# A change to a kernel

A Trainium2 kernel in raw Bass. Each change is traced through the code before it is run; then its result is given, and at the end why.

## The inputs

The reference program's inputs, by name, type and shape:

~~~text
dense_ctx: float32 [512, 16]
ids: int32 [512, 39]
tbl_0: float32 [1250, 16]
tbl_1: float32 [1000, 16]
tbl_2: float32 [125000, 16]
tbl_3: float32 [1250, 16]
tbl_4: float32 [1250, 16]
tbl_5: float32 [125000, 16]
tbl_6: float32 [125000, 16]
tbl_7: float32 [125000, 16]
tbl_8: float32 [125000, 16]
tbl_9: float32 [1250, 16]
tbl_10: float32 [1250, 16]
tbl_11: float32 [12500, 16]
tbl_12: float32 [12500, 16]
tbl_13: float32 [1000, 16]
tbl_14: float32 [1000, 16]
tbl_15: float32 [12500, 16]
tbl_16: float32 [1250, 16]
tbl_17: float32 [1250, 16]
tbl_18: float32 [12500, 16]
tbl_19: float32 [12500, 16]
tbl_20: float32 [12500, 16]
tbl_21: float32 [1250, 16]
tbl_22: float32 [12500, 16]
tbl_23: float32 [125000, 16]
tbl_24: float32 [125000, 16]
tbl_25: float32 [1250, 16]
tbl_26: float32 [125000, 16]
tbl_27: float32 [1250, 16]
tbl_28: float32 [12500, 16]
tbl_29: float32 [1000, 16]
tbl_30: float32 [125000, 16]
tbl_31: float32 [125000, 16]
tbl_32: float32 [12500, 16]
tbl_33: float32 [1000, 16]
tbl_34: float32 [125000, 16]
tbl_35: float32 [1000, 16]
tbl_36: float32 [1250, 16]
tbl_37: float32 [1250, 16]
tbl_38: float32 [12500, 16]
W_top1: float32 [272, 512]
b_top1: float32 [512]
W_top2: float32 [512, 256]
b_top2: float32 [256]
W_top3: float32 [256, 1]
L0_rec_w0: float32 [39, 39, 128]
L0_rec_w1: float32 [39, 64, 128]
L0_rec_w2: float32 [39, 64, 128]
L0_rec_b0: float32 [128]
L0_rec_b1: float32 [128]
L0_rec_b2: float32 [128]
~~~

## The kernel

This version passes the check below.

~~~python
import numpy as np
import concourse.bass as bass
from concourse import mybir
from contextlib import ExitStack
B, F, D = 512, 39, 16
SIZES = [1250, 1000, 125000, 1250, 1250, 125000, 125000, 125000, 125000, 1250, 1250, 12500, 12500,
         1000, 1000, 12500, 1250, 1250, 12500, 12500, 12500, 1250, 12500, 125000, 125000, 1250,
         125000, 1250, 12500, 1000, 125000, 125000, 12500, 1000, 125000, 1000, 1250, 1250, 12500]
S, HALF = 128, 64
BC = 32
N = BC * D
C = B // BC
GR, GB = 3, 11
PITCH = GR * GB * D
GP = GR * F
assert GR * GB >= BC
T1 = -(-F // 2)
COPIES = 3
ROWS = COPIES * F
assert HALF - 1 + 2 * T1 - 1 < ROWS
T0 = 7
ANCHORS = [(0, F, 0), (F, HALF - F, F - 2 * T0), (HALF, 19, 6), (HALF + 19, 45, 32)]
def field_of(p, t):
    return (p % HALF + p // HALF * T1 + t) % F
def anchor_of(p):
    first, _, row = next(a for a in reversed(ANCHORS) if a[0] <= p)
    return (row + p - first) % F
def pairs_of_layer0():
    found = {}
    for t in range(T0):
        for p in range(S):
            pair = frozenset((anchor_of(p), field_of(p, t)))
            found.setdefault(pair, (p, t))
    assert len(found) == F * (F + 1) // 2
    return found
PARTS = [(0, 4), (4, 8), (8, 14), (14, T1)]
def part_of(t):
    return next(q for q, (first, end) in enumerate(PARTS) if first <= t < end)
DENSE = 16
H1, H2 = 512, 256
WHOLE, LOW_DVE, LOW_POOL = "whole", "low part by VectorE", "low part by GpSimd"
STACKED = "whole, its second tile split and stacked"
LETTER = {"w": WHOLE, "d": LOW_DVE, "p": LOW_POOL, "h": STACKED}
KINDS = {1: "wpwpwppddh", 0: "wdww", 2: "wpwpwwpdph"}
def groups_of(layer, tiles, partitions):
    found, t = [], 0
    for letter in KINDS[layer]:
        n = min(2, tiles - t)
        found.append((layer, t, n, partitions[t:t + n], LETTER[letter]))
        t += n
    assert t == tiles
    return found
L1_GROUPS = groups_of(1, T1, [S] * (T1 - 1) + [HALF])
L0_GROUPS = groups_of(0, T0, [S] * T0)
L2_GROUPS = groups_of(2, T1, [S] * (T1 - 1) + [HALF])
BODY = L1_GROUPS + L0_GROUPS + L2_GROUPS
N1, N0 = len(L1_GROUPS), len(L0_GROUPS)
LAYER0 = range(N1, N1 + N0)
SPLIT = [i for i, g in enumerate(BODY) if g[4] in (LOW_DVE, LOW_POOL)]
STACKS = [i for i, g in enumerate(BODY) if g[4] == STACKED]
RING = 8
PART_RING = 3
TURN = -(-len(BODY) // RING) * RING
PART_TURN = -(-len(SPLIT) // PART_RING) * PART_RING
WHOLES = [i for i, g in enumerate(BODY) if g[4] in (WHOLE, STACKED)]
WEIGHT_ORDER = [*LAYER0, *range(N1), *range(N1 + N0, len(BODY))]
GATHERS_BY = [0, 2, 4, 6, 8, 9, 10, 11]
FIRST_GATHERS = next(n for n, upto in enumerate(GATHERS_BY) if upto)
PAIRED = [0,2]
assert all(i % 2 == 0 and BODY[i][:1] == BODY[i + 1][:1] and BODY[i][3] == BODY[i + 1][3] for i in PAIRED)
LOW_LAG = 2
COUNTED = {
    "all": lambda g: True,
    "split": lambda g: g[4] in (LOW_DVE, LOW_POOL),
    "stacked": lambda g: g[4] == STACKED,
    LOW_DVE: lambda g: g[4] == LOW_DVE,
    LOW_POOL: lambda g: g[4] == LOW_POOL,
}
def count(what, c, index):
    counts = COUNTED[what]
    in_layer0 = sum(counts(BODY[i]) for i in LAYER0)
    here = sum(counts(g) for g in BODY[:index + 1])
    if isinstance(c, int) and c == -1:
        return here - sum(counts(g) for g in L1_GROUPS)
    if isinstance(c, int) and c == C - 1 and index >= N1 + N0:
        here -= in_layer0
    return c * sum(counts(g) for g in BODY) + (in_layer0 + here)
def before_in_slot(c, position, ring, turn, members):
    back = 0
    while True:
        position -= ring
        if position < 0:
            position, back = position + turn, back + 1
        if position >= len(members):
            continue
        index = members[position]
        if isinstance(c, int):
            if c - back < -1:
                return None
            if c - back == -1 and index not in LAYER0:
                continue
            if c - back == C - 1 and index in LAYER0:
                continue
        return c - back, index
def dlrm_cin_kernel(nc, ids, base, tables, dense, w0a, w0b, b0, bx0, w1, b1, bx1, w2, b2,
                    wt1, bt1, wt2, bt2, wt3, out):
    fp32, fp32r, i32 = mybir.dt.float32, mybir.dt.float32r, mybir.dt.int32
    ALU, ACT, AX = mybir.AluOpType, mybir.ActivationFunctionType, mybir.AxisListType
    RELU = ACT.Relu
    ctx = ExitStack()
    with ctx:
        def sb(name, shape, dt=fp32):
            return ctx.enter_context(nc.sbuf_tensor(name, shape, dt))
        def bank(name):
            return ctx.enter_context(nc.psum_tensor(name, [128, N], fp32))
        def sem(name):
            return ctx.enter_context(nc.semaphore(name))
        x0_rows = nc.dram_tensor("x0_rows", [C, ROWS, PITCH], fp32, kind="Internal")
        ids_sb = sb("ids_sb", [GP, C * GB], i32)
        base_sb = sb("base_sb", [GP, 1], i32)
        rows_sb = sb("rows_sb", [GP, GB], i32)
        gathered = sb("gathered", [GP, GB * D])
        x0_same = sb("x0_same", [128, 2, N])
        x0_rep = sb("x0_rep", [128, 2 * T1, PITCH])
        products = sb("products", [128, RING, 2, N])
        high = sb("high", [128, PART_RING, 2, N], fp32r)
        low = sb("low", [128, PART_RING, 2, N], fp32r)
        stacks = sb("stacks", [128, len(STACKS), N], fp32r)
        w_whole = sb("w_whole", [128, len(WHOLES), 2, S])
        w_stack_high = sb("w_stack_high", [128, len(STACKS), S], fp32r)
        w_stack_low = sb("w_stack_low", [HALF, len(STACKS), S], fp32r)
        w_high = sb("w_high", [128, len(SPLIT), 2, S], fp32r)
        w_low = sb("w_low", [128, len(SPLIT), 2, S], fp32r)
        b0_sb, bx0_sb = sb("b0_sb", [128, 1]), sb("bx0_sb", [128, 1])
        b1_sb, bx1_sb = sb("b1_sb", [128, 1]), sb("bx1_sb", [128, 1])
        b2_sb = sb("b2_sb", [128, 1])
        direct01 = sb("direct01", [128, N])
        direct2 = sb("direct2", [128, N])
        logit01 = sb("logit01", [128, B])
        logit2 = sb("logit2", [128, B])
        bt1_sb = sb("bt1_sb", [128, H1 // 128])
        bt2_sb = sb("bt2_sb", [128, H2 // 128])
        def staged(first, p, tiles):
            flat = x0_rep[0:p, T1:2 * T1, :].rearrange("p t n -> p (t n)")
            return flat[:, first * S:(first + tiles) * S].rearrange("p (t s) -> p t s", s=S)
        w0a_sb, w0b_sb, w0_sb = staged(0, S, T0), staged(T0, S, T0), staged(2 * T0, S, T0)
        w1_sb, w2_sb = staged(3 * T0, 128, T1), staged(3 * T0 + T1, 128, T1)
        w_sb = [w0_sb, w1_sb, w2_sb]
        wt1_sb = x0_rep[:, 0:2, 0:H1]
        wt1d_sb = x0_rep[0:DENSE, 2, 0:H1]
        dense_sb = x0_rep[0:DENSE, 3, 0:B]
        wt2_sb = x0_rep[:, 4:8, 0:H2]
        wt3_sb = x0_rep[:, 8, 0:H2 // 128]
        early_dense = products[0:DENSE, RING - 1, 0, :]
        early_wt1d = products[0:DENSE, RING - 1, 1, :]
        assert all(i % RING != RING - 1 for i in LAYER0)
        hidden1 = products[:, 0:2, :, :].rearrange("p a b n -> p (a b) n")
        hidden2 = products[:, 2, :, :]
        y_sb = products[0:1, 3, 0, :]
        z = [bank("z0"), bank("z1"), bank("z2")]
        xk = [bank("xk0"), bank("xk1")]
        spare = [bank("spare0"), bank("spare1"), bank("spare2")]
        EARLY = len(spare)
        z_hidden1 = [spare[0], spare[1], spare[2], z[0]]
        z_hidden2 = [z[1], xk[0]]
        z_y = xk[1]
        ids_loaded = sem("ids_loaded")
        rows_made = sem("rows_made")
        gather_done = sem("gather_done")
        x0_written = sem("x0_written")
        w0_loaded = sem("w0_loaded")
        w0_added = sem("w0_added")
        w1_loaded = sem("w1_loaded")
        w2_loaded = sem("w2_loaded")
        w_rounded = sem("w_rounded")
        w_copied = sem("w_copied")
        biases_loaded = sem("biases_loaded")
        early_loaded = sem("early_loaded")
        top_loaded = sem("top_loaded")
        same_loaded = sem("same_loaded")
        rep_loaded = [sem(f"rep_loaded{q}") for q in range(len(PARTS))]
        made = sem("made")
        rounded = sem("rounded")
        low_by = {LOW_DVE: sem("low_by_dve"), LOW_POOL: sem("low_by_pool")}
        stack_rounded, stack_low = sem("stack_rounded"), sem("stack_low")
        w_stack_rounded, w_stack_made = sem("w_stack_rounded"), sem("w_stack_made")
        used = sem("used")
        xk0_ready, xk1_ready = sem("xk0_ready"), sem("xk1_ready")
        direct0_ready, direct1_ready = sem("direct0_ready"), sem("direct1_ready")
        direct2_ready = sem("direct2_ready")
        logit01_ready, logit2_ready = sem("logit01_ready"), sem("logit2_ready")
        hidden1_done, hidden1_ready = sem("hidden1_done"), sem("hidden1_ready")
        hidden2_done, hidden2_ready = sem("hidden2_done"), sem("hidden2_ready")
        y_done, y_ready = sem("y_done"), sem("y_ready")
        stored = sem("stored")
        def part_slot(index):
            return SPLIT.index(index) % PART_RING
        def wait_slot(engine, c, index):
            before = before_in_slot(c, index, RING, TURN, range(len(BODY)))
            if before:
                kind = BODY[before[1]][4]
                if kind in low_by:
                    engine.wait_ge(low_by[kind], count(kind, *before))
                else:
                    engine.wait_ge(used, count("all", *before))
        def wait_part_slot(engine, c, index):
            before = before_in_slot(c, SPLIT.index(index), PART_RING, PART_TURN, SPLIT)
            if before:
                engine.wait_ge(used, count("all", *before))
        def low_part(engine, ops, c, index):
            _, _, n, (p, *_), kind = BODY[index]
            wait_part_slot(engine, c, index)
            engine.wait_ge(rounded, count("split", c, index))
            slot = part_slot(index)
            ops.tensor_tensor(low[0:p, slot, 0:n, :], products[0:p, index % RING, 0:n, :],
                              high[0:p, slot, 0:n, :].bitcast(fp32), ALU.subtract).then_inc(low_by[kind], 1)
        block = ctx.enter_context(nc.Block())
        @block.sync
        def _(sp):
            def write_x0(c):
                dst = x0_rows[bass.ds(c, 1), 0:1, :]
                dst = bass.AP(dst.tensor, dst.offset, [[GB * D, GP], [F * PITCH, COPIES], [1, GB * D]])
                src = gathered[:, :].unsqueeze(1).broadcast_to([GP, COPIES, GB * D])
                sp.wait_ge(gather_done, 16 * GB * (c + 1))
                sp.dma_start(dst, src).then_inc(x0_written, 16)
            def load_same(c, half):
                sp.wait_ge(x0_written, 16 * (c + 1))
                for p, n, row in ANCHORS:
                    src = x0_rows[bass.ds(c, 1), row:row + 1, 0:N]
                    src = bass.AP(src.tensor, src.offset, [[PITCH, n], [1, N]])
                    sp.dma_start(x0_same[p:p + n, half, :], src).then_inc(same_loaded, 16)
            def load_replicated(c, half, q):
                first, end = PARTS[q]
                for e in range(2):
                    src = x0_rows[bass.ds(c, 1), T1 * e + first:T1 * e + first + 1, :]
                    src = bass.AP(src.tensor, src.offset, [[PITCH, HALF], [1, (end - first) * PITCH]])
                    dst = x0_rep[e * HALF:(e + 1) * HALF, half * T1 + first:half * T1 + end, :]
                    sp.dma_start(dst.rearrange("p t n -> p (t n)"), src).then_inc(rep_loaded[q], 16)
            sp.dma_start(ids_sb[:, :], ids).then_inc(ids_loaded, 16)
            sp.dma_start(base_sb[:, :], base).then_inc(ids_loaded, 16)
            sp.dma_start(w0a_sb, w0a).then_inc(w0_loaded, 16)
            sp.dma_start(w0b_sb, w0b).then_inc(w0_loaded, 16)
            write_x0(0)
            load_same(0, 0)
            for q in range(len(PARTS)):
                load_replicated(0, 0, q)
            write_x0(1)
            sp.wait_ge(same_loaded, 16 * len(ANCHORS))
            load_same(1, 1)
            sp.wait_ge(w_copied, len(BODY))
            sp.wait_ge(w_stack_made, len(STACKS))
            for q in range(len(PARTS)):
                sp.wait_ge(rep_loaded[q], 32)
                load_replicated(1, 1, q)
            sp.wait_ge(made, count("all", -1, N1 + N0 - 1))
            for c in range(2, C):
                write_x0(c)
                sp.wait_ge(same_loaded, 16 * len(ANCHORS) * c)
                load_same(c, c % 2)
                for q, (_, end) in enumerate(PARTS):
                    sp.wait_ge(rep_loaded[q], 32 * c)
                    sp.wait_ge(made, count("all", c - 2, N1 + N0 + (end - 1) // 2))
                    load_replicated(c, c % 2, q)
            sp.wait_ge(made, count("all", C - 2, len(BODY) - 1))
            sp.dma_start(dense_sb, dense).then_inc(top_loaded, 16)
            sp.dma_start(wt1_sb, wt1[0:256, :].rearrange("(t p) m -> p t m", p=128)).then_inc(top_loaded, 16)
            sp.dma_start(wt1d_sb, wt1[256:256 + DENSE, :]).then_inc(top_loaded, 16)
            sp.dma_start(wt2_sb, wt2.rearrange("(t p) m -> p t m", p=128)).then_inc(top_loaded, 16)
            sp.dma_start(wt3_sb, wt3).then_inc(top_loaded, 16)
            sp.wait_ge(y_ready, 1)
            sp.dma_start(out.rearrange("b a -> a b"), y_sb).then_inc(stored, 16)
            sp.wait_ge(stored, 16)
        @block.gpsimd
        def _(pool):
            def make_rows(c, first=False):
                if not first:
                    pool.wait_ge(gather_done, 16 * GB * c)
                    pool.wait_ge(x0_written, 16 * c)
                nc.gpsimd.tensor_tensor(rows_sb[:, :], ids_sb[:, bass.ds(c * GB, GB)],
                                        base_sb[:, 0:1].broadcast_to([GP, GB]), ALU.add).then_inc(rows_made, 1)
            def gather(j):
                pool.indirect_dma_start(out=gathered[:, j * D:(j + 1) * D], out_offset=None, in_=tables,
                                        in_offset=bass.IndirectOffsetOnAxis(ap=rows_sb[:, j:j + 1], axis=0)) \
                    .then_inc(gather_done, 16)
            def body(c, gathers=True):
                last = isinstance(c, int) and c == C - 1
                mine = [i for i, g in enumerate(BODY) if g[4] == LOW_POOL and not (last and i in LAYER0)]
                sent = 0
                for n, index in enumerate(mine):
                    if gathers and n == 0:
                        make_rows(c + 2)
                    if gathers and n == FIRST_GATHERS:
                        pool.wait_ge(rows_made, c + 3)
                    low_part(pool, nc.gpsimd, c, index)
                    if gathers:
                        upto = GATHERS_BY[n]
                        for j in range(sent, upto):
                            gather(j)
                        sent = upto
            pool.wait_ge(ids_loaded, 32)
            for c in range(2):
                make_rows(c, first=(c == 0))
                pool.wait_ge(rows_made, c + 1)
                for j in range(GB):
                    gather(j)
            for index in LAYER0:
                if BODY[index][4] == LOW_POOL:
                    low_part(pool, nc.gpsimd, -1, index)
            body(0)
            with pool.Fori(1, C - 2) as c:
                body(c)
            body(C - 2, gathers=False)
            body(C - 1, gathers=False)
        @block.vector
        def _(dve):
            def multiply(c, index):
                layer, t, n, (p, *_), _ = BODY[index]
                pair = index in PAIRED
                slots = products[0:p, index % RING, 0:n, :]
                if pair:
                    n += BODY[index + 1][2]
                    slots = products[0:p, index % RING:index % RING + 2, :, :].rearrange("p a b n -> p (a b) n")
                if layer == 0:
                    half = (c + 1) % 2
                    row = x0_same[0:p, bass.ds(half, 1), :].rearrange("p a n -> p (a n)")
                else:
                    half = c % 2
                    row = xk[layer - 1][0:p, :]
                rep = x0_rep[0:p, bass.ds(half * T1 + t, n), 0:N]
                nc.vector.tensor_tensor(slots, rep, row.unsqueeze(1).broadcast_to([p, n, N]),
                                        ALU.mult).then_inc(made, 1 + pair)
            def logits01(c):
                dve.wait_ge(direct1_ready, c + 1)
                nc.vector.tensor_reduce(logit01[:, bass.ds(c * BC, BC)],
                                        direct01[:, :].rearrange("s (b d) -> s b d", d=D),
                                        axis=AX.X, op=ALU.add).then_inc(logit01_ready, 1)
            def logits2(c):
                dve.wait_ge(direct2_ready, c + 1)
                nc.vector.tensor_reduce(logit2[:, bass.ds(c * BC, BC)],
                                        direct2[:, :].rearrange("s (b d) -> s b d", d=D),
                                        axis=AX.X, op=ALU.add).then_inc(logit2_ready, 1)
            def make_low(c, index):
                if index in STACKS:
                    dve.wait_ge(stack_rounded, count("stacked", c, index))
                    at = STACKS.index(index)
                    nc.vector.tensor_tensor(stacks[HALF:128, at, :], products[0:HALF, index % RING, 1, :],
                                            stacks[0:HALF, at, :].bitcast(fp32), ALU.subtract).then_inc(stack_low, 1)
                else:
                    low_part(dve, nc.vector, c, index)
            def body(c, indices):
                late = []
                for index in indices:
                    layer, t, n, _, kind = BODY[index]
                    if layer == 1:
                        if t == 0:
                            dve.wait_ge(xk0_ready, c + 1)
                        if t == PARTS[part_of(t)][0]:
                            dve.wait_ge(rep_loaded[part_of(t)], 32 * (c + 1))
                    if layer == 0:
                        if t == 0:
                            dve.wait_ge(same_loaded, 16 * len(ANCHORS) * (c + 2))
                        if t == PARTS[part_of(t)][0]:
                            dve.wait_ge(rep_loaded[part_of(t)], 32 * (c + 2))
                    if layer == 2 and t == 0:
                        while late:
                            make_low(c, late.pop(0))
                        dve.wait_ge(xk1_ready, c + 1)
                    if index - 1 not in PAIRED:
                        wait_slot(dve, c, index)
                        if index in PAIRED:
                            wait_slot(dve, c, index + 1)
                        multiply(c, index)
                    if kind in (LOW_DVE, STACKED):
                        late.append(index)
                    while late and late[0] <= index - LOW_LAG:
                        make_low(c, late.pop(0))
                    if index == 8 and not (isinstance(c, int) and c == 0):
                        logits2(c - 1)
                    if index == N1 + N0 + 4:
                        logits01(c)
                for index in late:
                    make_low(c, index)
            everything = range(len(BODY))
            dve.wait_ge(w0_loaded, 32)
            nc.vector.tensor_tensor(w0_sb, w0a_sb, w0b_sb, ALU.add).then_inc(w0_added, 1)
            dve.wait_ge(w0_added, 1)
            for n_taken, index in enumerate(WEIGHT_ORDER):
                layer, t, n, (p, *_), kind = BODY[index]
                if index == 0:
                    dve.wait_ge(w1_loaded, 16)
                if index == N1 + N0:
                    dve.wait_ge(w2_loaded, 16)
                if index in WHOLES:
                    nc.vector.tensor_copy(w_whole[0:p, WHOLES.index(index), 0:n, :],
                                          w_sb[layer][0:p, t:t + n, :]).then_inc(w_copied, 1)
                else:
                    at = SPLIT.index(index)
                    dve.wait_ge(w_rounded, sum(i in SPLIT for i in WEIGHT_ORDER[:n_taken + 1]))
                    nc.vector.tensor_tensor(w_low[0:p, at, 0:n, :], w_sb[layer][0:p, t:t + n, :],
                                            w_high[0:p, at, 0:n, :].bitcast(fp32),
                                            ALU.subtract).then_inc(w_copied, 1)
            for at, index in enumerate(STACKS):
                layer, t = BODY[index][:2]
                dve.wait_ge(w_stack_rounded, at + 1)
                nc.vector.tensor_tensor(w_stack_low[:, at, :], w_sb[layer][0:HALF, t + 1, :],
                                        w_stack_high[0:HALF, at, :].bitcast(fp32), ALU.subtract) \
                    .then_inc(w_stack_made, 1)
            body(-1, LAYER0)
            body(0, everything)
            with dve.Fori(1, C - 1) as c:
                body(c, everything)
            body(C - 1, [i for i in everything if i not in LAYER0])
            logits2(C - 1)
        @block.tensor
        def _(pe):
            tiles = [T0, T1, T1]
            def contract(c, index):
                layer, t, n, partitions, kind = BODY[index]
                slot, out = index % RING, z[layer][:, :]
                if kind == STACKED:
                    at, stack = WHOLES.index(index), STACKS.index(index)
                    pe.wait_ge(made, count("all", c, index))
                    nc.tensor.matmul(out, w_whole[:, at, 0, :], products[:, slot, 0, :], start=False, stop=False)
                    pe.wait_ge(stack_low, count("stacked", c, index))
                    nc.tensor.matmul(out, w_stack_high[:, stack, :], stacks[:, stack, :], start=False, stop=False)
                    mm = nc.tensor.matmul(out, w_stack_low[:, stack, :], stacks[0:HALF, stack, :],
                                          start=False, stop=True)
                elif kind == WHOLE:
                    at = WHOLES.index(index)
                    pe.wait_ge(made, count("all", c, index))
                    for i, p in enumerate(partitions):
                        mm = nc.tensor.matmul(out, w_whole[0:p, at, i, :], products[0:p, slot, i, :],
                                              start=(t + i == 0), stop=(t + i == tiles[layer] - 1))
                else:
                    at, part = SPLIT.index(index), part_slot(index)
                    pe.wait_ge(rounded, count("split", c, index))
                    for i, p in enumerate(partitions):
                        nc.tensor.matmul(out, w_high[0:p, at, i, :], high[0:p, part, i, :],
                                         start=(t + i == 0), stop=False)
                        nc.tensor.matmul(out, w_low[0:p, at, i, :], high[0:p, part, i, :], start=False, stop=False)
                    pe.wait_ge(low_by[kind], count(kind, c, index))
                    for i, p in enumerate(partitions):
                        mm = nc.tensor.matmul(out, w_high[0:p, at, i, :], low[0:p, part, i, :],
                                              start=False, stop=(t + i == tiles[layer] - 1))
                mm.then_inc(used, 1)
            def body(c, indices):
                first = isinstance(c, int) and c == 0
                for index in indices:
                    layer, t = BODY[index][:2]
                    if t == 0 and layer == 0 and not (isinstance(c, int) and c < 0):
                        pe.wait_ge(direct0_ready, c + 1)
                    if t == 0 and layer == 1 and not first:
                        pe.wait_ge(direct1_ready, c)
                    if t == 0 and layer == 2 and not first:
                        pe.wait_ge(direct2_ready, c)
                    contract(c, index)
            everything = range(len(BODY))
            pe.wait_ge(w_copied, len(BODY))
            pe.wait_ge(w_stack_made, len(STACKS))
            pe.wait_ge(early_loaded, 32)
            for m in range(EARLY):
                nc.tensor.matmul(z_hidden1[m][:, :], early_wt1d[:, m * 128:(m + 1) * 128], early_dense,
                                 start=True, stop=False)
            body(-1, LAYER0)
            body(0, everything)
            with pe.Fori(1, C - 1) as c:
                body(c, everything)
            body(C - 1, range(N1))
            def add_logits(m, source, logits, cols, stop=False):
                return nc.tensor.matmul(z_hidden1[m][:, cols], wt1_sb[:, source, m * 128:(m + 1) * 128],
                                        logits[:, cols], start=False, stop=stop)
            before_last, of_last = slice(0, B - BC), slice(B - BC, B)
            pe.wait_ge(top_loaded, 16 * 5)
            pe.wait_ge(direct0_ready, C)
            for m in range(EARLY, H1 // 128):
                nc.tensor.matmul(z_hidden1[m][:, :], wt1d_sb[:, m * 128:(m + 1) * 128], dense_sb,
                                 start=True, stop=False)
            pe.wait_ge(logit01_ready, C - 1)
            pe.wait_ge(logit2_ready, C - 1)
            for m in range(H1 // 128):
                add_logits(m, 0, logit01, before_last)
                add_logits(m, 1, logit2, before_last)
            body(C - 1, range(N1 + N0, len(BODY)))
            pe.wait_ge(logit01_ready, C)
            for m in range(H1 // 128):
                add_logits(m, 0, logit01, of_last)
            pe.wait_ge(logit2_ready, C)
            for m in range(H1 // 128):
                add_logits(m, 1, logit2, of_last, stop=True).then_inc(hidden1_done, 1)
            for k in range(H1 // 128):
                pe.wait_ge(hidden1_ready, k + 1)
                for m in range(H2 // 128):
                    mm = nc.tensor.matmul(z_hidden2[m][:, :], wt2_sb[:, k, m * 128:(m + 1) * 128], hidden1[:, k, :],
                                          start=(k == 0), stop=(k == H1 // 128 - 1))
                    if k == H1 // 128 - 1:
                        mm.then_inc(hidden2_done, 1)
            for k in range(H2 // 128):
                pe.wait_ge(hidden2_ready, k + 1)
                mm = nc.tensor.matmul(z_y[0:1, :], wt3_sb[:, k:k + 1], hidden2[:, k, :],
                                      start=(k == 0), stop=(k == H2 // 128 - 1))
            mm.then_inc(y_done, 1)
        @block.scalar
        def _(act):
            act.dma_start(b0_sb[:, :], b0).then_inc(biases_loaded, 16)
            act.dma_start(bx0_sb[:, :], bx0).then_inc(biases_loaded, 16)
            act.dma_start(b1_sb[:, :], b1).then_inc(biases_loaded, 16)
            act.dma_start(bx1_sb[:, :], bx1).then_inc(biases_loaded, 16)
            act.dma_start(b2_sb[:, :], b2).then_inc(biases_loaded, 16)
            for staging, w, loaded in ((w1_sb, w1, w1_loaded), (w2_sb, w2, w2_loaded)):
                act.dma_start(staging, w).then_inc(loaded, 16)
            act.dma_start(early_dense, dense).then_inc(early_loaded, 16)
            act.dma_start(early_wt1d, wt1[256:256 + DENSE, :]).then_inc(early_loaded, 16)
            act.dma_start(bt1_sb[:, :], bt1).then_inc(biases_loaded, 16)
            act.dma_start(bt2_sb[:, :], bt2).then_inc(biases_loaded, 16)
            def relu(out, in_, bias):
                return nc.scalar.activation(out, in_, RELU, bias=bias)
            def round_high(c, index):
                _, _, n, (p, *_), _ = BODY[index]
                if index in STACKS:
                    at = STACKS.index(index)
                    if not (isinstance(c, int) and c == 0):
                        act.wait_ge(used, count("all", c - 1, index))
                    act.wait_ge(made, count("all", c, index))
                    nc.scalar.activation(stacks[0:HALF, at, :], products[0:HALF, index % RING, 1, :],
                                         ACT.Copy).then_inc(stack_rounded, 1)
                    return
                slot = part_slot(index)
                wait_part_slot(act, c, index)
                act.wait_ge(made, count("all", c, index))
                nc.scalar.activation(high[0:p, slot, 0:n, :], products[0:p, index % RING, 0:n, :],
                                     ACT.Copy).then_inc(rounded, 1)
            def after_layer0(c):
                act.wait_ge(used, count("all", c, N1 + N0 - 1))
                relu(xk[0][HALF:S, :], z[0][HALF:S, :], bx0_sb[HALF:S, :])
                relu(xk[0][0:HALF, :], z[0][HALF:S, :], bx0_sb[HALF:S, :]).then_inc(xk0_ready, 1)
                if not (isinstance(c, int) and c < 0):
                    act.wait_ge(logit01_ready, c + 1)
                relu(direct01[0:HALF, :], z[0][0:HALF, :], b0_sb[0:HALF, :]).then_inc(direct0_ready, 1)
            def after_layer1(c):
                act.wait_ge(used, count("all", c, N1 - 1))
                relu(xk[1][0:HALF, :], z[1][0:HALF, :], bx1_sb[0:HALF, :])
                relu(xk[1][HALF:S, :], z[1][0:HALF, :], bx1_sb[0:HALF, :]).then_inc(xk1_ready, 1)
                relu(direct01[HALF:S, :], z[1][HALF:S, :], b1_sb[HALF:S, :]).then_inc(direct1_ready, 1)
            def after_layer2(c, first=False):
                act.wait_ge(used, count("all", c, len(BODY) - 1))
                if not first:
                    act.wait_ge(logit2_ready, c)
                relu(direct2[:, :], z[2][:, :], b2_sb[:, :]).then_inc(direct2_ready, 1)
            def body(c):
                first, last = isinstance(c, int) and c == 0, isinstance(c, int) and c == C - 1
                for index in range(len(BODY)):
                    if index == 4 and not first:
                        after_layer2(c - 1, first=isinstance(c, int) and c == 1)
                    if index == N1 + 2:
                        after_layer1(c)
                    if index == N1 + N0 + 4 and not last:
                        after_layer0(c)
                    if index in SPLIT + STACKS and not (last and index in LAYER0):
                        round_high(c, index)
            for n_taken, index in enumerate(WEIGHT_ORDER):
                layer, t, n, (p, *_), kind = BODY[index]
                if index == N1:
                    act.wait_ge(w0_added, 1)
                if index == 0:
                    act.wait_ge(w1_loaded, 16)
                if index == N1 + N0:
                    act.wait_ge(w2_loaded, 16)
                if index in STACKS:
                    nc.scalar.activation(w_stack_high[:, STACKS.index(index), :], w_sb[layer][:, t + 1, :],
                                         ACT.Copy).then_inc(w_stack_rounded, 1)
                if index in SPLIT:
                    nc.scalar.activation(w_high[0:p, SPLIT.index(index), 0:n, :],
                                         w_sb[layer][0:p, t:t + n, :], ACT.Copy).then_inc(w_rounded, 1)
            act.wait_ge(biases_loaded, 16 * 7)
            for index in LAYER0:
                if index in SPLIT:
                    round_high(-1, index)
            after_layer0(-1)
            body(0)
            body(1)
            with act.Fori(2, C - 2) as c:
                body(c)
            body(C - 2)
            body(C - 1)
            after_layer2(C - 1)
            for m in range(H1 // 128):
                act.wait_ge(hidden1_done, m + 1)
                relu(hidden1[:, m, :], z_hidden1[m][:, :], bt1_sb[:, m:m + 1]).then_inc(hidden1_ready, 1)
            for m in range(H2 // 128):
                act.wait_ge(hidden2_done, m + 1)
                relu(hidden2[:, m, :], z_hidden2[m][:, :], bt2_sb[:, m:m + 1]).then_inc(hidden2_ready, 1)
            act.wait_ge(y_done, 1)
            nc.scalar.activation(y_sb, z_y[0:1, :], ACT.Copy).then_inc(y_ready, 1)
def kernel(**inputs):
    import numpy as _np
    import concourse.bacc as _bacc
    from concourse import mybir as _mybir
    from concourse.bass_utils import run_bass_kernel_spmd as _run
    a = {k: _np.asarray(v) for k, v in inputs.items()}
    batch = (_np.arange(C)[None, :, None] * BC + _np.arange(GR)[:, None, None] * GB + _np.arange(GB)[None, None, :])
    ids = a["ids"][batch % B]
    ids = ids.transpose(3, 0, 1, 2).reshape(GP, C * GB)
    starts = _np.concatenate([[0], _np.cumsum(SIZES)[:-1]]).astype(_np.int32)
    base = _np.repeat(starts, GR).reshape(GP, 1)
    tables = _np.concatenate([a[f"tbl_{f}"] for f in range(F)], axis=0)
    at0a, at0b = _np.full((S, T0), F * F), _np.full((S, T0), F * F)
    for p, t in pairs_of_layer0().values():
        x, y = anchor_of(p), field_of(p, t)
        at0a[p, t] = x * F + y
        if x != y:
            at0b[p, t] = y * F + x
    p, t = _np.arange(S)[:, None], _np.arange(T1)[None, :]
    p = _np.where((p >= HALF) & (t == T1 - 1), p - HALF, p)
    at1 = field_of(p, t) * HALF + p % HALF
    order = _np.concatenate([_np.arange(HALF, S), _np.arange(HALF)])
    w0 = _np.concatenate([a["L0_rec_w0"].reshape(F * F, S), _np.zeros((1, S), _np.float32)])[:, order]
    b0, b1 = a["L0_rec_b0"][order], a["L0_rec_b1"]
    arrays = {
        "ids": ids, "base": base, "tables": tables, "dense": a["dense_ctx"].T,
        "w0a": w0[at0a], "w0b": w0[at0b],
        "b0": b0.reshape(S, 1), "bx0": _np.tile(b0[HALF:], 2).reshape(S, 1),
        "w1": a["L0_rec_w1"].reshape(F * HALF, S)[at1], "b1": b1.reshape(S, 1), "bx1": _np.tile(b1[:HALF], 2).reshape(S, 1),
        "w2": a["L0_rec_w2"].reshape(F * HALF, S)[at1], "b2": a["L0_rec_b2"].reshape(S, 1),
        "wt1": a["W_top1"], "bt1": a["b_top1"].reshape(H1 // 128, 128).T,
        "wt2": a["W_top2"], "bt2": a["b_top2"].reshape(H2 // 128, 128).T,
        "wt3": a["W_top3"].reshape(H2 // 128, 128).T,
    }
    nc = _bacc.Bacc("TRN2", target_bir_lowering=False, num_devices=1)
    sent, args = {}, []
    for name, v in arrays.items():
        v = _np.ascontiguousarray(v)
        sent[f"in_{name}"] = v
        args.append(nc.dram_tensor(f"in_{name}", v.shape, _mybir.dt.from_np(v.dtype), kind="ExternalInput").ap())
    args.append(nc.dram_tensor("out_y", (B, 1), _mybir.dt.float32, kind="ExternalOutput").ap())
    dlrm_cin_kernel(nc, *args)
    return _run(nc, [sent], core_ids=[0]).results[0]["out_y"]
~~~

## The check

Each version is built for the chip and then run in the instruction-level simulator with its race detector on. The run must end, and the outputs must be finite and agree with the reference within bounds. A version can fail by a data race, a semaphore race, a deadlock, NaN or inf, wrong values, a read of memory that it has not written, or a refusal by the build. The simulator fills memory that was never written with NaN and refuses most reads of bytes that still belong to an earlier tile. The race detector takes semaphore waits and drains, with what follows from them, as order. Queue order serves between TensorE's matmuls and transposes, except in the row-tile case below; on another engine it does not order a compute instruction's write after an earlier compute instruction's read, whatever the distance. It also counts as data races, when nothing orders them, two engines on one PSUM bank and 32-partition quadrant, reads included; two matmuls from different row tiles of one tiling mode into one bank and quadrant; and two Pool instructions in which different Q7 cores both read or both write the same 16 partitions, the cores being counted from each operand's start partition. A wait on an engine's compute instruction covers its earlier compute instructions. Most reads of SBUF or PSUM bytes last written under another tensor's name are refused, padding included.

## Change 1, to the kernel above

~~~diff
--- before.py
+++ after.py
@@ -10,10 +10,9 @@
 BC = 32
 N = BC * D
 C = B // BC
-GR, GB = 3, 11
-PITCH = GR * GB * D
-GP = GR * F
-assert GR * GB >= BC
+GP, GB = 128, 10
+FULL, PART = 120, 6
+assert FULL * GB + (GP - FULL) * PART == F * BC and PART <= GB
 T1 = -(-F // 2)
 COPIES = 3
 ROWS = COPIES * F
@@ -41,7 +40,7 @@
 WHOLE, LOW_DVE, LOW_POOL = "whole", "low part by VectorE", "low part by GpSimd"
 STACKED = "whole, its second tile split and stacked"
 LETTER = {"w": WHOLE, "d": LOW_DVE, "p": LOW_POOL, "h": STACKED}
-KINDS = {1: "wpwpwppddh", 0: "wdww", 2: "wpwpwwpdph"}
+KINDS = {1: "pwppwpwddh", 0: "dwww", 2: "wdwpwpwpwh"}
 def groups_of(layer, tiles, partitions):
     found, t = [], 0
     for letter in KINDS[layer]:
@@ -64,8 +63,6 @@
 PART_TURN = -(-len(SPLIT) // PART_RING) * PART_RING
 WHOLES = [i for i, g in enumerate(BODY) if g[4] in (WHOLE, STACKED)]
 WEIGHT_ORDER = [*LAYER0, *range(N1), *range(N1 + N0, len(BODY))]
-GATHERS_BY = [0, 2, 4, 6, 8, 9, 10, 11]
-FIRST_GATHERS = next(n for n, upto in enumerate(GATHERS_BY) if upto)
 PAIRED = [0,2]
 assert all(i % 2 == 0 and BODY[i][:1] == BODY[i + 1][:1] and BODY[i][3] == BODY[i + 1][3] for i in PAIRED)
 LOW_LAG = 2
@@ -115,13 +112,13 @@
             return ctx.enter_context(nc.psum_tensor(name, [128, N], fp32))
         def sem(name):
             return ctx.enter_context(nc.semaphore(name))
-        x0_rows = nc.dram_tensor("x0_rows", [C, ROWS, PITCH], fp32, kind="Internal")
+        x0_rows = nc.dram_tensor("x0_rows", [C, ROWS, N], fp32, kind="Internal")
         ids_sb = sb("ids_sb", [GP, C * GB], i32)
-        base_sb = sb("base_sb", [GP, 1], i32)
-        rows_sb = sb("rows_sb", [GP, GB], i32)
-        gathered = sb("gathered", [GP, GB * D])
+        base_sb = sb("base_sb", [GP, GB], i32)
+        rows_sb = sb("rows_sb", [GP, C * GB], i32)
+        gathered = sb("gathered", [GP, 2, GB * D])
         x0_same = sb("x0_same", [128, 2, N])
-        x0_rep = sb("x0_rep", [128, 2 * T1, PITCH])
+        x0_rep = sb("x0_rep", [128, 2 * T1, N])
         products = sb("products", [128, RING, 2, N])
         high = sb("high", [128, PART_RING, 2, N], fp32r)
         low = sb("low", [128, PART_RING, 2, N], fp32r)
@@ -215,25 +212,30 @@
             ops.tensor_tensor(low[0:p, slot, 0:n, :], products[0:p, index % RING, 0:n, :],
                               high[0:p, slot, 0:n, :].bitcast(fp32), ALU.subtract).then_inc(low_by[kind], 1)
         block = ctx.enter_context(nc.Block())
+        WRITES = 2
         @block.sync
         def _(sp):
             def write_x0(c):
-                dst = x0_rows[bass.ds(c, 1), 0:1, :]
-                dst = bass.AP(dst.tensor, dst.offset, [[GB * D, GP], [F * PITCH, COPIES], [1, GB * D]])
-                src = gathered[:, :].unsqueeze(1).broadcast_to([GP, COPIES, GB * D])
                 sp.wait_ge(gather_done, 16 * GB * (c + 1))
-                sp.dma_start(dst, src).then_inc(x0_written, 16)
+                for first, n, entries in ((0, FULL, GB), (FULL, GP - FULL, PART)):
+                    row = first * GB * D // N
+                    dst = x0_rows[bass.ds(c, 1), row:row + 1, :]
+                    dst = bass.AP(dst.tensor, dst.offset + first * GB * D % N,
+                                  [[entries * D, n], [F * N, COPIES], [1, entries * D]])
+                    src = gathered[first:first + n, c % 2, 0:entries * D]
+                    sp.dma_start(dst, src.unsqueeze(1).broadcast_to([n, COPIES, entries * D])) \
+                        .then_inc(x0_written, 16)
             def load_same(c, half):
-                sp.wait_ge(x0_written, 16 * (c + 1))
+                sp.wait_ge(x0_written, 16 * WRITES * (c + 1))
                 for p, n, row in ANCHORS:
                     src = x0_rows[bass.ds(c, 1), row:row + 1, 0:N]
-                    src = bass.AP(src.tensor, src.offset, [[PITCH, n], [1, N]])
+                    src = bass.AP(src.tensor, src.offset, [[N, n], [1, N]])
                     sp.dma_start(x0_same[p:p + n, half, :], src).then_inc(same_loaded, 16)
             def load_replicated(c, half, q):
                 first, end = PARTS[q]
                 for e in range(2):
                     src = x0_rows[bass.ds(c, 1), T1 * e + first:T1 * e + first + 1, :]
-                    src = bass.AP(src.tensor, src.offset, [[PITCH, HALF], [1, (end - first) * PITCH]])
+                    src = bass.AP(src.tensor, src.offset, [[N, HALF], [1, (end - first) * N]])
                     dst = x0_rep[e * HALF:(e + 1) * HALF, half * T1 + first:half * T1 + end, :]
                     sp.dma_start(dst.rearrange("p t n -> p (t n)"), src).then_inc(rep_loaded[q], 16)
             sp.dma_start(ids_sb[:, :], ids).then_inc(ids_loaded, 16)
@@ -272,45 +274,33 @@
             sp.wait_ge(stored, 16)
         @block.gpsimd
         def _(pool):
-            def make_rows(c, first=False):
-                if not first:
-                    pool.wait_ge(gather_done, 16 * GB * c)
-                    pool.wait_ge(x0_written, 16 * c)
-                nc.gpsimd.tensor_tensor(rows_sb[:, :], ids_sb[:, bass.ds(c * GB, GB)],
-                                        base_sb[:, 0:1].broadcast_to([GP, GB]), ALU.add).then_inc(rows_made, 1)
-            def gather(j):
-                pool.indirect_dma_start(out=gathered[:, j * D:(j + 1) * D], out_offset=None, in_=tables,
-                                        in_offset=bass.IndirectOffsetOnAxis(ap=rows_sb[:, j:j + 1], axis=0)) \
-                    .then_inc(gather_done, 16)
-            def body(c, gathers=True):
-                last = isinstance(c, int) and c == C - 1
-                mine = [i for i, g in enumerate(BODY) if g[4] == LOW_POOL and not (last and i in LAYER0)]
-                sent = 0
-                for n, index in enumerate(mine):
-                    if gathers and n == 0:
-                        make_rows(c + 2)
-                    if gathers and n == FIRST_GATHERS:
-                        pool.wait_ge(rows_made, c + 3)
-                    low_part(pool, nc.gpsimd, c, index)
-                    if gathers:
-                        upto = GATHERS_BY[n]
-                        for j in range(sent, upto):
-                            gather(j)
-                        sent = upto
+            def gather(c):
+                if c >= 2:
+                    pool.wait_ge(x0_written, 16 * WRITES * (c - 1))
+                for j in range(GB):
+                    row = rows_sb[:, c * GB + j:c * GB + j + 1]
+                    pool.indirect_dma_start(out=gathered[:, c % 2, j * D:(j + 1) * D], out_offset=None, in_=tables,
+                                            in_offset=bass.IndirectOffsetOnAxis(ap=row, axis=0)) \
+                        .then_inc(gather_done, 16)
+            def body(c):
+                for index in range(len(BODY)):
+                    if index == N1 and c + 2 < C:
+                        gather(c + 2)
+                    if BODY[index][4] == LOW_POOL and not (c == C - 1 and index in LAYER0):
+                        low_part(pool, nc.gpsimd, c, index)
             pool.wait_ge(ids_loaded, 32)
-            for c in range(2):
-                make_rows(c, first=(c == 0))
-                pool.wait_ge(rows_made, c + 1)
-                for j in range(GB):
-                    gather(j)
+            nc.gpsimd.tensor_tensor(rows_sb[:, :].rearrange("p (c j) -> p c j", j=GB),
+                                    ids_sb[:, :].rearrange("p (c j) -> p c j", j=GB),
+                                    base_sb[:, :].unsqueeze(1).broadcast_to([GP, C, GB]),
+                                    ALU.add).then_inc(rows_made, 1)
+            pool.wait_ge(rows_made, 1)
+            gather(0)
+            gather(1)
             for index in LAYER0:
                 if BODY[index][4] == LOW_POOL:
                     low_part(pool, nc.gpsimd, -1, index)
-            body(0)
-            with pool.Fori(1, C - 2) as c:
+            for c in range(C):
                 body(c)
-            body(C - 2, gathers=False)
-            body(C - 1, gathers=False)
         @block.vector
         def _(dve):
             def multiply(c, index):
@@ -597,11 +587,12 @@
     from concourse import mybir as _mybir
     from concourse.bass_utils import run_bass_kernel_spmd as _run
     a = {k: _np.asarray(v) for k, v in inputs.items()}
-    batch = (_np.arange(C)[None, :, None] * BC + _np.arange(GR)[:, None, None] * GB + _np.arange(GB)[None, None, :])
-    ids = a["ids"][batch % B]
-    ids = ids.transpose(3, 0, 1, 2).reshape(GP, C * GB)
+    p, j = _np.arange(GP)[:, None], _np.arange(GB)[None, :]
+    entry = _np.where(p < FULL, p * GB + j, FULL * GB + (p - FULL) * PART + _np.minimum(j, PART - 1))
+    field, batch = entry // BC, entry % BC
+    ids = a["ids"][_np.arange(C)[None, :, None] * BC + batch[:, None, :], field[:, None, :]].reshape(GP, C * GB)
     starts = _np.concatenate([[0], _np.cumsum(SIZES)[:-1]]).astype(_np.int32)
-    base = _np.repeat(starts, GR).reshape(GP, 1)
+    base = starts[field]
     tables = _np.concatenate([a[f"tbl_{f}"] for f in range(F)], axis=0)
     at0a, at0b = _np.full((S, T0), F * F), _np.full((S, T0), F * F)
     for p, t in pairs_of_layer0().values():
~~~

### Trace

1. The hunks in order.
 - Constants: GP=128, GB=10, FULL=120, PART=6 replace the 3x11 layout. PITCH becomes N=512.
 - KINDS: layer 1 "pwppwpwddh", layer 0 "dwww", layer 2 "wdwpwpwpwh". This moves SPLIT, WHOLES, the part slots and the `low_by` counts.
 - GATHERS_BY and FIRST_GATHERS are removed.
 - Buffers: `x0_rows` [16,117,512], `base_sb` [128,10], `rows_sb` [128,160], `gathered` [128,2,160], `x0_rep` [128,40,512].
 - SP: `write_x0` becomes two DMAs on `x0_written`, with WRITES=2; the load strides become N.
 - Pool: one ADD makes all rows, `gather(c)` uses half c%2, and a Python loop replaces Fori. `make_rows` goes, with its waits on `gather_done` and `x0_written`.
 - Host: `ids` and `base` are laid out by entry.

2. Layout. 120*10+8*6 = 1248 = 39*32, so the assert holds. Partition p<120 holds entries 10p..10p+9. The first DMA writes elements 0..19199 with partition step 160. The second begins at 1200*16=19200, which is row 37 (37*512=18944) plus 256, the value of `first * GB * D % N`. Its 8 partitions of 96 elements end at 19968=39*512. The copy step F*N=19968 gives rows 0..116 complete. The largest row that `load_replicated` reads is 63+20+19=102. `load_same` reads whole rows inside the three copies. Every byte read has been written.

3. Host side. For p>=120, columns 6..9 repeat the last entry through `minimum(j, PART-1)`. They gather valid rows that `0:entries * D` never stores. The ids index as (batch, field) with shape (128,16,10), so column c*10+j matches `rows_sb[:, c*GB+j]`. `base = starts[field]` is int32 [128,10]. Values agree.

4. The row ADD on Pool has int32 inputs and output in SBUF, with views [128,16,10] and a middle broadcast. The Trainium skill's GPSIMD page calls such an all-32-bit add exact. It waits `ids_loaded` 32, the total of two DMAs, and the gathers wait `rows_made` 1. This closes.

5. Space. `w_whole` gains one group (1024 B), `w_high` and `w_low` lose one each (2048 B), and `x0_rep` loses 40*16*4=2560 B. `rows_sb` gains 596 B, `gathered` 576 B, `base_sb` 36 B, and `ids_sb` loses 64 B. The net is a decrease. The staging half holds 20*512=10240 elements against (21+40)*128=7808 used.

6. KINDS. SPLIT = [0,2,3,5,7,8,10,15,17,19,21], 11 members, with PART_TURN 12. Position 11 is empty and is skipped by `if position >= len(members): continue`. At c, position 2 (index 3) therefore goes back to position 8 (index 17 of c-1), in the same slot 2. Position 0 goes to 9 (index 19). For c=0, position 0 goes 9, then 6, which is index 10 at c=-1: count("all",-1,10)=11-10=1, the first `used`. At C-1, index 19 skips index 10 and lands on index 5. These close.

7. Product slots. Is index 8's slot safe now that index 0 is "p"? `wait_slot` takes `low_by[LOW_POOL]`, and the low part itself waited `rounded`, so both readers are covered. For c=0, index 2 goes back to index 10 at -1, kind "d": count(LOW_DVE,-1,10)=3-2=1, the increment flushed by `for index in late`. Pair 2 also waits for index 3's slot, last held by index 11: `used` 2. Indices 10..13 use slots 2..5, away from slot 7 with the early dense data.

8. PE. The split branch opens z with `start=(t + i == 0)` on its first high matmul, so indices 0 and 10 as split groups clear the bits correctly. Layers 1 and 2 still end in "h" with stop=True. In the weight preparation, index 10 comes first: ACT waits `w0_added` at N1, and VectorE waits `w_rounded` 1. Index 0 waits `w1_loaded` on both engines.

9. Is there a cycle? ACT at index 4 waits for `used` of (c-1,23), which needs `stack_low` 23, flushed at the end of VectorE's previous body; its `stack_rounded` came earlier on ACT. Rounding index 5 needs `used` of index 0, then Pool's low 0, then `rounded` 1 of that trip, already issued. Pool's gather(c+2) at index 10 waits x0_written 32(c+1), for which SP needs gathers through c and older `made` counts. No cycle appears.

10. `x0_written`. Can writes of c and c+1 mix in a wait? SP issues write_x0(c), then `load_same` waits `16 * WRITES * (c + 1)` before write_x0(c+1). Values 32, 64, ..., 512 are each met by complete sets. gather(2) waits 32, so half 0 has been read out before it is overwritten. The read-before-overwrite side closes.

11. `gather_done`. Which increments meet SP's `sp.wait_ge(gather_done, 16 * GB * (c + 1))`? At c=0 the value is 160. The old Pool code ran gathers 0, then `pool.wait_ge(gather_done, 16 * GB * c)` in make_rows(1), and only then gathers 1. The new code is `gather(0)` followed by `gather(1)`. The only wait inside is `if c >= 2`, which neither call takes. Twenty indirect DMAs, worth 320, can be in flight on one semaphore.

12. Does Pool queue order rescue it? The Trainium skill's DMA page says the 16 engines finish independently, each posting +1, and that two in-flight DMAs sharing a semaphore can let a later one's early completions fill the earlier count. It asks for one semaphore per in-flight slot. Here gather(0)'s last DMA could stand at 15 while one engine's +1 from gather(1) brings the sum to 160. write_x0(0) would then read `gathered[:, 0, ...]` before its last column has fully landed. Separate halves do not separate the semaphore.

13. Is this only a start-up matter? At trip c=5, gather(7) waits x0_written 192, meaning writes 0..5. That proves gathers through 5 finished, but not gather 6. SP's wait for write_x0(6), at 1120, can then take increments of gather(7). At c=13, gather(15) can overlap gather(14) likewise. The last value, 2560, is the full total and is unambiguous.

14. Is there another order? Nothing on Pool waits `gather_done` any more, and low_part(0..5) waits only `rounded` and `used`. For gather(1) there is not even a low part between, since layer 0 has no "p". The other reused load semaphores are guarded: SP waits `same_loaded` 64 and `rep_loaded[q]` 32 before issuing their next sets. Here that guard is gone.

15. Weighing. Layout, counts, slots, legality and space close. The fault is at SP's first `gather_done` wait, where increments of gather(1) can stand in for those of gather(0) on the first set. The possible early read of `gathered` follows from the same ambiguity, so a data-race report is the second candidate. Wrong values would depend on timing. The forecast is a semaphore race on `gather_done`.

Verdict before the run: it fails with a semaphore race (chance of passing: 8 in 100).

### Result

The version failed with a semaphore race.

~~~text
SemaphoreRace: SP (I-57) waits for semaphore $102 gather_done >= 160, which can be met by Pool (I-462) (incremented it to 16), Pool (I-465) (incremented it to 32), Pool (I-468) (incremented it to 48), Pool (I-471) (incremented it to 64), Pool (I-474) (incremented it to 80), Pool (I-477) (incremented it to 96), Pool (I-480) (incremented it to 112), Pool (I-483) (incremented it to 128), Pool (I-486) (incremented it to 144), Pool (I-489) (incremented it to 160) and also by Pool (I-492) (incremented it to 176), Pool (I-495) (incremented it to 192), Pool (I-498) (incremented it to 208), Pool (I-501) (incremented it to 224), Pool (I-504) (incremented it to 240), Pool (I-507) (incremented it to 256), Pool (I-510) (incremented it to 272), Pool (I-513) (incremented it to 288), Pool (I-516) (incremented it to 304), Pool (I-519) (incremented it to 320): on hardware the wait may pass after either.
~~~

## Trying a fix

Step 11 found it: I-57 is `write_x0(0)`'s wait for 160; I-462 to I-489 are `gather(0)`'s ten increments, I-492 to I-519 are `gather(1)`'s. One semaphore per half of `gathered` separates the sets, covers step 13's later trips and keeps two sets in flight.

~~~diff
--- before.py
+++ after.py
@@ -164,5 +164,5 @@
         ids_loaded = sem("ids_loaded")
         rows_made = sem("rows_made")
-        gather_done = sem("gather_done")
+        gather_done = [sem(f"gather_done{half}") for half in range(2)]
         x0_written = sem("x0_written")
         w0_loaded = sem("w0_loaded")
@@ -217,5 +217,5 @@
         def _(sp):
             def write_x0(c):
-                sp.wait_ge(gather_done, 16 * GB * (c + 1))
+                sp.wait_ge(gather_done[c % 2], 16 * GB * (c // 2 + 1))
                 for first, n, entries in ((0, FULL, GB), (FULL, GP - FULL, PART)):
                     row = first * GB * D // N
@@ -282,5 +282,5 @@
                     pool.indirect_dma_start(out=gathered[:, c % 2, j * D:(j + 1) * D], out_offset=None, in_=tables,
                                             in_offset=bass.IndirectOffsetOnAxis(ap=row, axis=0)) \
-                        .then_inc(gather_done, 16)
+                        .then_inc(gather_done[c % 2], 16)
             def body(c):
                 for index in range(len(BODY)):
~~~

The next set on each semaphore is `gather(c + 2)`, issued only after `x0_written` reaches 32(c+1). SP writes set c after its gather wait, so the new increments follow that wait. Each semaphore ends at 8 sets times 160, or 1280, and SP's last wait on each asks for 1280. One semaphore is added. The remaining risk is a second fault in the regrouped `KINDS` or the new layout, hidden until now. Chance of passing: 88 in 100.

The patched version passed the check.

The pass confirms that the waits for even and odd sets are now unambiguous in the check; the patched version was not run on a chip. It cures the fault and adds no wait, so two sets may still be in flight and no part of the change is undone; the cost is one semaphore. The three edits ran together, and no run isolates the later trips.

## Why change 1 failed

The Trainium skill's DMA page gives the rule: the engines finish independently, so a later DMA's early completions can fill an earlier count. Before the change, `pool.wait_ge(gather_done, 16 * GB * c)` in `make_rows`, 176 ahead of the second set, kept the sets apart. By that page a chip could be harmed: `write_x0(0)` might copy part of `gathered` before it lands. That outcome is not run.

The trace in hindsight. The forecast was right, and by the reported cause; steps 11 and 12 decided it. Three sentences are false, none of which the forecast rests on. Step 7 says that the increment for index 10 at c=-1 is flushed by `for index in late`: in `body(-1, LAYER0)` the loop `while late and late[0] <= index - LOW_LAG` already makes that low part at index 12, since 10 <= 12 - 2; the count of 1 stands. Step 13 says that `x0_written` 192 proves gathers through 5 finished: `gather(6)` waits for an `x0_written` of only 160, so its increments may meet SP's wait for 960, and write 5 does not prove that `gather(5)` landed. Step 14 says that no low part stands before `gather(1)` because layer 0 has no "p": the two calls are adjacent, and the layer 0 loop comes after both, whatever its kinds. The recount agrees with the waits of 192 and 1120 in step 13 and with the slot and weight sums of steps 5 to 7. The message shows only the first wait; the later overlaps of step 13 are not run alone, but follow from the same lines. The data race that step 15 ranked second hangs on the same ambiguity, and the check reports none in the patched version. That version's pass settles, for the check, the doubts on layout, part slots and cycles in steps 2 to 10.

To carry over. When a change removes a producer's wait on its own DMA semaphore, or double-buffers the data, check that a later set's increments on that semaphore are ordered either after the consumer's wait for the earlier set or after the increments which that wait counts, as the removed wait on `gather_done` ordered them. Separate buffer halves do not give that order: on one semaphore it must come from something else, such as the removed wait, and with a semaphore per half it must still hold between the sets that share one.
